# A change to a kernel

A Trainium2 kernel in Tile for eight cores. Each change is traced through the code before it is run; then its result is given, and at the end why.

## The inputs

From the reference program:

~~~python
kernel_name = 'mk_adj_seq_d1_adj_r2_a7f8b7'
~~~

The reference program's inputs, by name, type and shape, before any split over the cores:

~~~text
x: bfloat16 [8, 1024, 256]
adj: bfloat16 [8, 1024, 1024]
L0_gnn_Wq: bfloat16 [256, 256]
L0_gnn_bq: bfloat16 [256]
L0_gnn_Wk: bfloat16 [256, 256]
L0_gnn_bk: bfloat16 [256]
L0_gnn_Wv: bfloat16 [256, 256]
L0_gnn_bv: bfloat16 [256]
L0_gnn_Wo: bfloat16 [256, 256]
L0_gnn_bo: bfloat16 [256]
L0_gnn_gamma: bfloat16 [256]
L0_gnn_beta: bfloat16 [256]
~~~

## The kernel

This version passes the check below.

~~~python
import math
import concourse.bass as bass
from concourse import mybir
from concourse.libnrt import ArmIdentity, PhysicalAddress, get_dma_mask_from_physical
from concourse.masks import make_identity
BF = mybir.dt.bfloat16
F32 = mybir.dt.float32
AF = mybir.ActivationFunctionType
OP = mybir.AluOpType
N, D, H, DK = 1024, 256, 8, 32
NT = N // 128
CH = [(0, 2), (2, 2), (4, 2), (6, 1), (7, 1)]
SCALE = 1.0 / math.sqrt(DK)
LOGICAL = [ArmIdentity(k, n=128).logical for k in range(128)]
def input_shard_spec():
    b = ("core_a", "core_b", "hbm")
    return {"x": (b, None, None), "adj": (b, None, None)}
def kernel(tc, ins, outs):
    nc = tc.nc
    x, adj, out = ins["x"][:, :, :], ins["adj"][:, :, :], outs[0][:, :, :]
    W = {k: ins["L0_gnn_W" + k][:, :] for k in "qkvo"}
    B = {k: ins["L0_gnn_b" + k][:] for k in "qkvo"}
    with (
        tc.tile_pool(name="const", bufs=1) as cp,
        tc.tile_pool(name="work", bufs=6) as wp,
        tc.tile_pool(name="small", bufs=4) as sp,
        tc.tile_pool(name="ps_s", bufs=3, space=bass.MemoryType.PSUM) as ps_s,
        tc.tile_pool(name="ps_o", bufs=1, space=bass.MemoryType.PSUM) as ps_o,
        tc.tile_pool(name="ps_m", bufs=1, space=bass.MemoryType.PSUM) as ps_m,
    ):
        ident = cp.tile([128, 128], BF, name="ident")
        make_identity(nc, ident[:])
        xr = x[0].rearrange("(p t) d -> p t d", t=NT)
        ar = adj[0].rearrange("(p t) k -> p t k", t=NT)
        xs = [cp.tile([128, 2, D], BF, name=f"xs{i}") for i in range(4)]
        wn = {k: cp.tile([128, 2, D], BF, name=f"wn_{k}") for k in "qkvo"}
        adjn = [cp.tile([128, nt, N], BF, name=f"adjn{c}") for c, (_, nt) in enumerate(CH)]
        bqk = cp.tile([4, 128], BF, name="bqk")
        bv2 = cp.tile([2, 128], BF, name="bv2")
        bo = cp.tile([1, D], BF, name="bo")
        gb = cp.tile([128, 2, D], BF, name="gb")
        def load_x(eng, i):
            eng.dma_start(xs[i][:], xr[:, 2 * i : 2 * i + 2, :])
        def load_w(eng, k):
            eng.dma_start(wn[k][:], W[k].rearrange("(a p) d -> p a d", p=128))
        def load_adj(eng, c):
            t0, nt = CH[c]
            eng.dma_start(adjn[c][:], ar[:, t0 : t0 + nt, :])
        load_x(nc.sync, 0)
        load_w(nc.scalar, "k")
        load_w(nc.sync, "q")
        nc.scalar.dma_start(bqk[0:2, :], B["q"].rearrange("(g p) -> g p", p=128))
        nc.scalar.dma_start(bqk[2:4, :], B["k"].rearrange("(g p) -> g p", p=128))
        load_x(nc.sync, 1)
        load_x(nc.sync, 2)
        load_x(nc.sync, 3)
        load_w(nc.sync, "v")
        load_adj(nc.sync, 0)
        load_adj(nc.sync, 1)
        load_w(nc.sync, "o")
        nc.sync.dma_start(bv2[:], B["v"].rearrange("(g p) -> g p", p=128))
        nc.sync.dma_start(bo[:], B["o"].unsqueeze(0))
        nc.sync.dma_start(gb[:, 0, :], ins["L0_gnn_gamma"][:].unsqueeze(0).to_broadcast([128, D]))
        nc.sync.dma_start(gb[:, 1, :], ins["L0_gnn_beta"][:].unsqueeze(0).to_broadcast([128, D]))
        for c in range(2, len(CH)):
            load_adj(nc.sync, c)
        one = cp.tile([128, 128], BF, name="one")
        nc.vector.memset(one[:], 1.0)
        mhalf = cp.tile([128, 2], F32, name="mhalf")
        nc.vector.memset(mhalf[:], -0.5)
        warm = sp.tile([128, 1], F32, name="warm")
        nc.scalar.activation(warm[:], mhalf[:, 0:1], AF.Exp)
        wT = {k: cp.tile([128, 2, D], BF, name=f"wT_{k}") for k in "qkvo"}
        xT = cp.tile([128, 2, N], BF, name="xT")
        qT = cp.tile([128, 2, N], BF, name="qT")
        kT = cp.tile([128, 2, N], BF, name="kT")
        v_sb = cp.tile([128, NT, H, DK + 1], BF, name="v_sb")
        nc.vector.memset(v_sb[:, :, :, DK : DK + 1], 1.0)
        adjT = [cp.tile([128, NT, nt, 128], BF, name=f"adjT{c}") for c, (_, nt) in enumerate(CH)]
        bT = cp.tile([128, 4], F32, name="bT")
        bvT = cp.tile([128, 2], BF, name="bvT")
        brow = cp.tile([1, D], BF, name="brow")
        onat = [cp.tile([128, nt, 2, 128], BF, name=f"onat{c}") for c, (_, nt) in enumerate(CH)]
        oT = [cp.tile([128, 2, nt * 128], BF, name=f"oT{c}") for c, (_, nt) in enumerate(CH)]
        ysb = [cp.tile([128, nt, D], BF, name=f"ysb{c}") for c, (_, nt) in enumerate(CH)]
        recv = [cp.tile([128, 8, nt * D], BF, name=f"recv{c}") for c, (_, nt) in enumerate(CH)]
        outv = out.rearrange("r (p t) d -> p r t d", t=NT)
        S_, V_ = nc.scalar, nc.vector
        LAST = len(CH) - 1
        fins = {}
        def ps(pool, shape, dt):
            if pool == "s":
                return ps_s.tile(shape, dt, name="s_ps", tag="s")
            if pool == "o":
                return ps_o.tile(shape, dt, name="o_ps", tag="o")
            return ps_m.tile(shape, dt, name="m_ps", tag="m")
        def evict(eng, dst, src, bias=None):
            if eng is nc.scalar:
                if bias is None:
                    nc.scalar.copy(dst, src)
                else:
                    nc.scalar.activation(dst, src, AF.Identity, bias=bias)
            elif bias is None:
                nc.vector.tensor_copy(dst, src)
            else:
                nc.vector.tensor_scalar(dst, src, bias, None, op0=OP.add)
        def w_mm(pt, k, gs):
            for a in range(2):
                for n, g in enumerate(gs):
                    nc.tensor.transpose(
                        pt[:, a, n * 128 : (n + 1) * 128], wn[k][:, g, a * 128 : (a + 1) * 128], ident[:]
                    )
        def x_mm(pt, i):
            for a in range(2):
                for j in range(2):
                    nc.tensor.transpose(
                        pt[:, a, j * 128 : (j + 1) * 128], xs[i][:, j, a * 128 : (a + 1) * 128], ident[:]
                    )
        def proj_mm(pp, k, g, i):
            for a in range(2):
                nc.tensor.matmul(
                    pp, wT[k][:, a, g * 128 : (g + 1) * 128], xT[:, a, i * 256 : (i + 1) * 256], start=(a == 0), stop=(a == 1)
                )
        def w_step(k, pool="m"):
            pt = ps(pool, [128, 2, 256], BF)
            w_mm(pt, k, [0, 1])
            return lambda: evict(V_, wT[k][:], pt[:])
        def wkq1_step():
            pt = ps("m", [128, 2, 2, 128], BF)
            w_mm(pt[:, 0], "k", [1])
            w_mm(pt[:, 1], "q", [1])
            def ev():
                evict(V_, wT["k"][:, :, 128:256], pt[:, 0])
                evict(V_, wT["q"][:, :, 128:256], pt[:, 1])
            return ev
        def p_step(k, g, pairs, pool="m"):
            pp = ps(pool, [128, len(pairs) * 256], F32)
            for n, i in enumerate(pairs):
                proj_mm(pp[:, n * 256 : (n + 1) * 256], k, g, i)
            dst = (kT if k == "k" else qT)[:, g, pairs[0] * 256 : (pairs[-1] + 1) * 256]
            col = (2 if k == "k" else 0) + g
            return lambda: evict(V_, dst, pp[:], bias=bT[:, col : col + 1])
        def v_step(i, pool="m"):
            pp = ps(pool, [128, 2, D], F32)
            for j in range(2):
                for a in range(2):
                    nc.tensor.matmul(
                        pp[:, j, :], xT[:, a, (2 * i + j) * 128 : (2 * i + j + 1) * 128], wT["v"][:, a, :],
                        start=(a == 0), stop=(a == 1),
                    )
            return lambda: evict(
                V_, v_sb[:, 2 * i : 2 * i + 2, :, 0:DK], pp[:].rearrange("p t (h d) -> p t h d", h=H)
            )
        def brow_step():
            pt = ps("m", [128, 2], BF)
            nc.tensor.transpose(pt[:], bv2[:], ident[0:2, 0:2])
            nc.vector.tensor_copy(bvT[:], pt[:])
            pb = ps("m", [1, D], F32)
            for a in range(2):
                nc.tensor.matmul(pb[:], bvT[:, a : a + 1], wT["o"][:, a, :], start=(a == 0), stop=False)
            nc.tensor.matmul(pb[:], one[0:1, 0:1], bo[:], start=False, stop=True)
            return lambda: evict(V_, brow[:], pb[:])
        def adj_step(c, hf, pool="m"):
            nt = CH[c][1]
            nj = 8 // nt
            pt = ps(pool, [128, nj, nt, 128], BF)
            src = adjn[c][:].rearrange("p t (k j) -> p t j k", j=NT)
            for j in range(nj):
                for t in range(nt):
                    nc.tensor.transpose(pt[:, j, t, :], src[:, t, hf * nj + j, :], ident[:])
            return lambda: nc.vector.tensor_scalar(
                adjT[c][:, hf * nj : hf * nj + nj, :, :], pt[:], 1e-8, None, op0=OP.max
            )
        def o_step(c, gs):
            nt = CH[c][1]
            pt = ps("m", [128, len(gs), nt, 128], BF)
            for n, g in enumerate(gs):
                for t in range(nt):
                    nc.tensor.transpose(pt[:, n, t, :], onat[c][:, t, g, :], ident[:])
            return lambda: evict(
                V_, oT[c][:, gs[0] : gs[-1] + 1, :], pt[:].rearrange("p g t q -> p g (t q)")
            )
        def y_step(c):
            t0, nt = CH[c]
            py = ps("m", [128, nt, D], F32)
            for t in range(nt):
                tt = t0 + t
                nc.tensor.matmul(py[:, t, :], ident[:], xs[tt // 2][:, tt % 2, :], start=True, stop=False)
                nc.tensor.matmul(py[:, t, :], one[0:1, 0:128], brow[:], start=False, stop=False)
                for g in range(2):
                    nc.tensor.matmul(
                        py[:, t, :], oT[c][:, g, t * 128 : (t + 1) * 128], wT["o"][:, g, :],
                        start=False, stop=(g == 1),
                    )
            def ev():
                st = sp.tile([128, nt, 6], F32, name="st")
                mv = sp.tile([128, nt, 2], F32, name="mv")
                rs = sp.tile([128, nt], F32, name="rs")
                z = sp.tile([128, nt, D], F32, name="z")
                for t in range(nt):
                    nc.vector.bn_stats(st[:, t, :], py[:, t, :])
                for t in range(nt):
                    nc.vector.bn_aggr(mv[:, t, :], st[:, t, :])
                nc.vector.tensor_scalar(rs[:], mv[:, :, 1], 1e-5, None, op0=OP.add)
                nc.gpsimd.tensor_tensor(rs[:], rs[:], mhalf[:, 0:nt], op=OP.pow)
                for t in range(nt):
                    nc.vector.scalar_tensor_tensor(
                        z[:, t, :], py[:, t, :], mv[:, t, 0:1], gb[:, 0, :], op0=OP.subtract, op1=OP.mult
                    )
                def fin():
                    for t in range(nt):
                        nc.vector.scalar_tensor_tensor(
                            ysb[c][:, t, :], z[:, t, :], rs[:, t : t + 1], gb[:, 1, :], op0=OP.mult, op1=OP.add
                        )
                fins[c] = fin
            return ev
        with tc.collective(
            replica_groups=[list(range(8))], shared_outs=[r[:] for r in recv], sems=len(CH)
        ) as cc:
            def exchange(c):
                t0, nt = CH[c]
                for arm in tc.SwitchCoreId([mybir.EngineType.Pool, mybir.EngineType.SP], n=128):
                    me = arm.logical % 8
                    base = int(arm) // 8 * 8
                    zero = next(PhysicalAddress.from_phys(k) for k in range(base, base + 8) if LOGICAL[k] % 8 == 0)
                    if me:
                        cc.remote_dma(
                            recv[c][:, me, :],
                            ysb[c][:].rearrange("p t d -> p (t d)"),
                            remote_sem=cc.sems[c],
                            pid=zero.pnc,
                            routing_id=zero.rid,
                            dma_engine_mask=get_dma_mask_from_physical(arm.pa.phys, zero.phys),
                        )
                    else:
                        total = sum(
                            bin(get_dma_mask_from_physical(k, zero.phys)).count("1")
                            for k in range(base, base + 8)
                            if k != zero.phys
                        )
                        if c == 0:
                            cc.wait_entry_barrier(synchronizes=[recv[0][:]])
                        cc.wait_inc(cc.sems[c], total, acquire=[recv[c][:]])
                        nc.sync.dma_start(outv[:, 0, t0 : t0 + nt, :], ysb[c][:])
                        nc.sync.dma_start(
                            outv[:, 1:8, t0 : t0 + nt, :],
                            recv[c][:, 1:8, :].rearrange("p r (t d) -> p r t d", t=nt),
                        )
            bats = []
            for c, (t0, nt) in enumerate(CH):
                for g in range(2):
                    nb = 2 * nt
                    bats += [(c, g, i, nb) for i in range(nb)]
            n = len(bats)
            sps, pes, pms, ops = {}, {}, {}, {}
            def score(b):
                c, g, i, nb = bats[b]
                t0, nt = CH[c]
                nk = NT // nb
                s = [ps("s", [128, 2, nk, nt * 128], F32) for _ in range(2)]
                for k2 in range(nk):
                    kt = i * nk + k2
                    for h in range(4):
                        r = h * DK
                        nc.tensor.matmul(
                            s[h // 2][:, h % 2, k2, :],
                            kT[r : r + DK, g, kt * 128 : (kt + 1) * 128],
                            qT[r : r + DK, g, t0 * 128 : (t0 + nt) * 128],
                            start=True,
                            stop=True,
                        )
                sps[b] = s
            def soft(b):
                pes[b] = wp.tile([128, 4, 512], BF, name="pe")
                s = sps.pop(b)
                for pr in range(2):
                    nc.scalar.activation(
                        pes[b][:, 2 * pr : 2 * pr + 2, :],
                        s[pr][:].rearrange("p h k q -> p h (k q)"),
                        AF.Exp,
                        scale=SCALE,
                    )
            def mask(b, eng, lo, hi):
                c, g, i, nb = bats[b]
                nt = CH[c][1]
                nk = NT // nb
                if b not in pms:
                    pms[b] = wp.tile([128, 4, nk, nt * 128], BF, name="pm")
                eng.tensor_tensor(
                    pms[b][:, lo:hi].rearrange("p h k q -> p h (k q)"),
                    pes[b][:, lo:hi, :],
                    adjT[c][:, i * nk : (i + 1) * nk, :, :]
                    .rearrange("p k t q -> p (k t q)")
                    .unsqueeze(1)
                    .to_broadcast([128, hi - lo, 512]),
                    op=OP.mult,
                )
            def pv(b):
                c, g, i, nb = bats[b]
                nt = CH[c][1]
                nk = NT // nb
                if i == 0:
                    ops[c, g] = ps("o", [128, nt, 4, DK + 1], F32)
                o, pm = ops[c, g], pms[b]
                for h in range(4):
                    for k2 in range(nk):
                        kt = i * nk + k2
                        for t in range(nt):
                            nc.tensor.matmul(
                                o[:, t, h, :],
                                pm[:, h, k2, t * 128 : (t + 1) * 128],
                                v_sb[:, kt, g * 4 + h, :],
                                start=(i == 0 and k2 == 0 and h == 0 and t == 0),
                                stop=(i == nb - 1 and k2 == nk - 1 and h == 3 and t == nt - 1),
                                skip_group_check=True,
                            )
            def norm(b):
                c, g, i, nb = bats[b]
                nt = CH[c][1]
                if i == nb - 1:
                    o = ops[c, g]
                    rc = sp.tile([128, nt, 4, 1], F32, name="rc")
                    nc.vector.reciprocal(rc[:], o[:, :, :, DK : DK + 1])
                    nc.vector.tensor_tensor(
                        onat[c][:, :, g, :].rearrange("p t (h d) -> p t h d", h=4),
                        o[:, :, :, 0:DK],
                        rc[:].to_broadcast([128, nt, 4, DK]),
                        op=OP.mult,
                    )
            ET = mybir.EngineType
            with tc.manual_schedule(engines={ET.PE, ET.DVE, ET.Activation, ET.Pool}):
                wu = ps("m", [128, 512], F32)
                for _ in range(16):
                    nc.tensor.matmul(wu[:, 0:128], one[:], one[:], start=True, stop=True)
                wx = ps("s", [128, 2, 2, 512], BF)
                w_mm(wx[:, 0, :, 0:128], "k", [0])
                x_mm(wx[:, 1, :, 0:256], 0)
                w_mm(wx[:, 0, :, 128:256], "q", [0])
                evict(V_, wT["k"][:, :, 0:128], wx[:, 0, :, 0:128])
                evict(S_, xT[:, :, 0:256], wx[:, 1, :, 0:256])
                evict(V_, wT["q"][:, :, 0:128], wx[:, 0, :, 128:256])
                x1 = ps("o", [128, 2, 256], BF)
                x_mm(x1, 1)
                evict(S_, xT[:, :, 256:512], x1[:])
                bp = ps("m", [128, 4], BF)
                nc.tensor.transpose(bp[:], bqk[:], ident[0:4, 0:4])
                nc.vector.tensor_copy(bT[:], bp[:])
                kq = ps("s", [128, 2, 512], F32)
                proj_mm(kq[:, 0, 0:256], "k", 0, 0)
                proj_mm(kq[:, 1, 0:256], "q", 0, 0)
                evict(V_, kT[:, 0, 0:256], kq[:, 0, 0:256], bias=bT[:, 2:3])
                evict(S_, qT[:, 0, 0:256], kq[:, 1, 0:256], bias=bT[:, 0:1])
                x2 = ps("s", [128, 2, 2, 512], BF)
                x_mm(x2[:, 0, :, 0:256], 2)
                x_mm(x2[:, 0, :, 256:512], 3)
                evict(V_, xT[:, :, 512:1024], x2[:, 0, :, 0:512])
                score(0)
                p_step("k", 0, [1])()
                w_mm(x2[:, 1, :, 0:256], "v", [0, 1])
                evict(V_, wT["v"][:], x2[:, 1, :, 0:256])
                A, C = {}, {}
                A[0] = [lambda: p_step("k", 0, [2, 3], "o")]
                C[0] = [lambda: adj_step(0, 0)]
                A[1] = [lambda: v_step(0, "o"), wkq1_step]
                C[1] = [lambda: adj_step(0, 1, "o")]
                A[2] = [lambda: p_step("k", 1, [0, 1]), lambda: p_step("q", 1, [0, 1], "o")]
                C[2] = [lambda: v_step(1)]
                A[3] = [lambda: v_step(2, "o"), lambda: p_step("k", 1, [2, 3])]
                C[3] = [lambda: v_step(3, "o")]
                A[4] = [lambda: p_step("q", 0, [1])]
                A[5] = [lambda: adj_step(1, 0)]
                A[6] = [lambda: adj_step(1, 1)]
                A[7] = [lambda: w_step("o")]
                C[7] = [brow_step]
                A[8] = [lambda: p_step("q", 0, [2, 3])]
                C[8] = [lambda: p_step("q", 1, [2, 3])]
                PV = {4: [0, 1], 5: [2, 3], 6: [4]}
                nxt = 5
                for w in range(7, n + 2):
                    PV[w] = []
                    while nxt <= w - 2 and nxt < n and len(PV[w]) < 2:
                        PV[w].append(nxt)
                        nxt += 1
                def put(d, w, f):
                    d.setdefault(w, []).append(f)
                post, mid = {}, {}
                f = 0
                for c, (t0, nt) in enumerate(CH):
                    nb = 2 * nt
                    if c > 1:
                        put(A, f - 3, lambda c=c: adj_step(c, 0))
                        if nt == 2:
                            put(A, f - 1, lambda c=c: adj_step(c, 1))
                    if c < LAST:
                        put(A, f + 2 * nb + 2, lambda c=c: o_step(c, [0, 1]))
                        put(C, f + 2 * nb + 2, lambda c=c: y_step(c))
                        post[f + 2 * nb + 3] = lambda c=c: (fins[c](), exchange(c))
                    else:
                        put(A, f + nb + 2, lambda c=c: o_step(c, [0]))
                    f += 2 * nb
                def dmask(b):
                    if b < n - 1:
                        mask(b, nc.vector, 2 if pool2(b) else 1, 4)
                    else:
                        mask(b, nc.vector, 2, 4)
                def pool2(b):
                    return b % 2 == 1 and 4 < b < n - 3
                for w in range(n + 2):
                    if w < n:
                        soft(w)
                    evs = [fn() for fn in A.get(w, [])]
                    if evs:
                        evs.pop(0)()
                    if 1 <= w <= n:
                        dmask(w - 1)
                    for e in evs:
                        e()
                    pvs = PV.get(w, [])
                    for b in pvs[:1]:
                        pv(b)
                        norm(b)
                    if w + 1 < n:
                        score(w + 1)
                    for fn in C.get(w, []):
                        fn()()
                    for b in pvs[1:]:
                        pv(b)
                        norm(b)
                    if w < n - 1:
                        mask(w, nc.gpsimd, 0, 2 if pool2(w) else 1)
                    elif w == n - 1:
                        mask(w, nc.vector, 0, 2)
                    if w in post:
                        post[w]()
                o_step(LAST, [1])()
                y_step(LAST)()
                fins[LAST]()
                exchange(LAST)
~~~

## The check

Each version is built for the chip and then run in the instruction-level simulator with its race detector on. The run must end, and the outputs must be finite and agree with the reference within bounds. A version can fail by a data race, a semaphore race, a deadlock, NaN or inf, wrong values, a read of memory that it has not written, or a refusal by the build. The simulator fills memory that was never written with NaN and refuses most reads of bytes that still belong to an earlier tile. Tile gives a tile its slot at its first write; tiles of one tag take their slots in the order in which the code first writes them, while other ready work may be reordered; a deadlock over slots is found when the kernel is built. The race detector takes semaphore waits and drains, with what follows from them, as order. Queue order serves between TensorE's matmuls and transposes, except in the row-tile case below; on another engine it does not order a compute instruction's write after an earlier compute instruction's read, whatever the distance. It also counts as data races, when nothing orders them, two engines on one PSUM bank and 32-partition quadrant, reads included; two matmuls from different row tiles of one tiling mode into one bank and quadrant; and two Pool instructions in which different Q7 cores both read or both write the same 16 partitions, the cores being counted from each operand's start partition. A wait on an engine's compute instruction covers its earlier compute instructions. Most reads of SBUF or PSUM bytes last written under another tensor's name are refused, padding included.

## Change 1, to the kernel above

~~~diff
--- before.py
+++ after.py
@@ -47,8 +47,8 @@
             t0, nt = CH[c]
             eng.dma_start(adjn[c][:], ar[:, t0 : t0 + nt, :])
         load_x(nc.sync, 0)
-        load_w(nc.scalar, "k")
-        load_w(nc.sync, "q")
+        nc.scalar.dma_start(wn["k"][:, 0, :], W["k"][0:128, :])
+        nc.sync.dma_start(wn["q"][:, 0, :], W["q"][0:128, :])
         nc.scalar.dma_start(bqk[0:2, :], B["q"].rearrange("(g p) -> g p", p=128))
         nc.scalar.dma_start(bqk[2:4, :], B["k"].rearrange("(g p) -> g p", p=128))
         load_x(nc.sync, 1)
@@ -56,6 +56,8 @@
         load_x(nc.sync, 3)
         load_w(nc.sync, "v")
         load_adj(nc.sync, 0)
+        nc.sync.dma_start(wn["k"][:, 1, :], W["k"][128:256, :])
+        nc.sync.dma_start(wn["q"][:, 1, :], W["q"][128:256, :])
         load_adj(nc.sync, 1)
         load_w(nc.sync, "o")
         nc.sync.dma_start(bv2[:], B["v"].rearrange("(g p) -> g p", p=128))
@@ -171,49 +173,55 @@
             return lambda: nc.vector.tensor_scalar(
                 adjT[c][:, hf * nj : hf * nj + nj, :, :], pt[:], 1e-8, None, op0=OP.max
             )
-        def o_step(c, gs):
+        def o_step(c, gs, pool="m"):
             nt = CH[c][1]
-            pt = ps("m", [128, len(gs), nt, 128], BF)
+            pt = ps(pool, [128, len(gs), nt, 128], BF)
             for n, g in enumerate(gs):
                 for t in range(nt):
                     nc.tensor.transpose(pt[:, n, t, :], onat[c][:, t, g, :], ident[:])
             return lambda: evict(
                 V_, oT[c][:, gs[0] : gs[-1] + 1, :], pt[:].rearrange("p g t q -> p g (t q)")
             )
-        def y_step(c):
+        pys = {}
+        def y_res(c, pool="m"):
             t0, nt = CH[c]
-            py = ps("m", [128, nt, D], F32)
+            py = pys[c] = ps(pool, [128, nt, D], F32)
             for t in range(nt):
                 tt = t0 + t
-                nc.tensor.matmul(py[:, t, :], ident[:], xs[tt // 2][:, tt % 2, :], start=True, stop=False)
-                nc.tensor.matmul(py[:, t, :], one[0:1, 0:128], brow[:], start=False, stop=False)
-                for g in range(2):
+                nc.tensor.matmul(py[:, t, :], ident[:], xs[tt // 2][:, tt % 2, :], start=(t == 0), stop=False,
+                                 skip_group_check=True)
+                nc.tensor.matmul(py[:, t, :], one[0:1, 0:128], brow[:], start=False, stop=False, skip_group_check=True)
+        def y_proj(c, gs):
+            nt = CH[c][1]
+            for t in range(nt):
+                for g in gs:
                     nc.tensor.matmul(
-                        py[:, t, :], oT[c][:, g, t * 128 : (t + 1) * 128], wT["o"][:, g, :],
-                        start=False, stop=(g == 1),
-                    )
-            def ev():
-                st = sp.tile([128, nt, 6], F32, name="st")
-                mv = sp.tile([128, nt, 2], F32, name="mv")
-                rs = sp.tile([128, nt], F32, name="rs")
-                z = sp.tile([128, nt, D], F32, name="z")
-                for t in range(nt):
-                    nc.vector.bn_stats(st[:, t, :], py[:, t, :])
-                for t in range(nt):
-                    nc.vector.bn_aggr(mv[:, t, :], st[:, t, :])
-                nc.vector.tensor_scalar(rs[:], mv[:, :, 1], 1e-5, None, op0=OP.add)
-                nc.gpsimd.tensor_tensor(rs[:], rs[:], mhalf[:, 0:nt], op=OP.pow)
+                        pys[c][:, t, :], oT[c][:, g, t * 128 : (t + 1) * 128], wT["o"][:, g, :],
+                        start=False, stop=(g == 1), skip_group_check=True,
+                    )
+        def y_ln(c):
+            nt = CH[c][1]
+            py = pys[c]
+            st = sp.tile([128, nt, 6], F32, name="st")
+            mv = sp.tile([128, nt, 2], F32, name="mv")
+            rs = sp.tile([128, nt], F32, name="rs")
+            z = sp.tile([128, nt, D], F32, name="z")
+            for t in range(nt):
+                nc.vector.bn_stats(st[:, t, :], py[:, t, :])
+            for t in range(nt):
+                nc.vector.bn_aggr(mv[:, t, :], st[:, t, :])
+            nc.vector.tensor_scalar(rs[:], mv[:, :, 1], 1e-5, None, op0=OP.add)
+            nc.gpsimd.tensor_tensor(rs[:], rs[:], mhalf[:, 0:nt], op=OP.pow)
+            for t in range(nt):
+                nc.vector.scalar_tensor_tensor(
+                    z[:, t, :], py[:, t, :], mv[:, t, 0:1], gb[:, 0, :], op0=OP.subtract, op1=OP.mult
+                )
+            def fin():
                 for t in range(nt):
                     nc.vector.scalar_tensor_tensor(
-                        z[:, t, :], py[:, t, :], mv[:, t, 0:1], gb[:, 0, :], op0=OP.subtract, op1=OP.mult
-                    )
-                def fin():
-                    for t in range(nt):
-                        nc.vector.scalar_tensor_tensor(
-                            ysb[c][:, t, :], z[:, t, :], rs[:, t : t + 1], gb[:, 1, :], op0=OP.mult, op1=OP.add
-                        )
-                fins[c] = fin
-            return ev
+                        ysb[c][:, t, :], z[:, t, :], rs[:, t : t + 1], gb[:, 1, :], op0=OP.mult, op1=OP.add
+                    )
+            fins[c] = fin
         with tc.collective(
             replica_groups=[list(range(8))], shared_outs=[r[:] for r in recv], sems=len(CH)
         ) as cc:
@@ -332,24 +340,27 @@
                 wu = ps("m", [128, 512], F32)
                 for _ in range(16):
                     nc.tensor.matmul(wu[:, 0:128], one[:], one[:], start=True, stop=True)
-                wx = ps("s", [128, 2, 2, 512], BF)
-                w_mm(wx[:, 0, :, 0:128], "k", [0])
-                x_mm(wx[:, 1, :, 0:256], 0)
-                w_mm(wx[:, 0, :, 128:256], "q", [0])
-                evict(V_, wT["k"][:, :, 0:128], wx[:, 0, :, 0:128])
-                evict(S_, xT[:, :, 0:256], wx[:, 1, :, 0:256])
-                evict(V_, wT["q"][:, :, 0:128], wx[:, 0, :, 128:256])
+                wk0 = ps("s", [128, 2, 128], BF)
+                w_mm(wk0, "k", [0])
+                evict(V_, wT["k"][:, :, 0:128], wk0[:])
+                x0 = ps("s", [128, 2, 256], BF)
+                x_mm(x0, 0)
+                evict(S_, xT[:, :, 0:256], x0[:])
+                wq0 = ps("s", [128, 2, 128], BF)
+                w_mm(wq0, "q", [0])
+                evict(V_, wT["q"][:, :, 0:128], wq0[:])
                 x1 = ps("o", [128, 2, 256], BF)
                 x_mm(x1, 1)
-                evict(S_, xT[:, :, 256:512], x1[:])
                 bp = ps("m", [128, 4], BF)
                 nc.tensor.transpose(bp[:], bqk[:], ident[0:4, 0:4])
                 nc.vector.tensor_copy(bT[:], bp[:])
-                kq = ps("s", [128, 2, 512], F32)
-                proj_mm(kq[:, 0, 0:256], "k", 0, 0)
-                proj_mm(kq[:, 1, 0:256], "q", 0, 0)
-                evict(V_, kT[:, 0, 0:256], kq[:, 0, 0:256], bias=bT[:, 2:3])
-                evict(S_, qT[:, 0, 0:256], kq[:, 1, 0:256], bias=bT[:, 0:1])
+                kp = ps("s", [128, 256], F32)
+                proj_mm(kp[:], "k", 0, 0)
+                qp = ps("s", [128, 256], F32)
+                proj_mm(qp[:], "q", 0, 0)
+                evict(V_, kT[:, 0, 0:256], kp[:], bias=bT[:, 2:3])
+                evict(S_, qT[:, 0, 0:256], qp[:], bias=bT[:, 0:1])
+                evict(V_, xT[:, :, 256:512], x1[:])
                 x2 = ps("s", [128, 2, 2, 512], BF)
                 x_mm(x2[:, 0, :, 0:256], 2)
                 x_mm(x2[:, 0, :, 256:512], 3)
@@ -383,21 +394,27 @@
                         nxt += 1
                 def put(d, w, f):
                     d.setdefault(w, []).append(f)
-                post, mid = {}, {}
+                D1, D2 = {}, {}
                 f = 0
                 for c, (t0, nt) in enumerate(CH):
                     nb = 2 * nt
                     if c > 1:
-                        put(A, f - 3, lambda c=c: adj_step(c, 0))
+                        put(A, f - (3 if c == LAST else 2), lambda c=c: adj_step(c, 0))
                         if nt == 2:
                             put(A, f - 1, lambda c=c: adj_step(c, 1))
-                    if c < LAST:
-                        put(A, f + 2 * nb + 2, lambda c=c: o_step(c, [0, 1]))
-                        put(C, f + 2 * nb + 2, lambda c=c: y_step(c))
-                        post[f + 2 * nb + 3] = lambda c=c: (fins[c](), exchange(c))
-                    else:
-                        put(A, f + nb + 2, lambda c=c: o_step(c, [0]))
+                    e = f + 2 * nb + 1
+                    if c < LAST - 1:
+                        put(C, e + 1, lambda c=c: put(D1, e_of[c] + 2, o_step(c, [0, 1])))
+                        put(C, e + 2, lambda c=c: y_res(c))
+                        put(C, e + 3, lambda c=c: y_proj(c, [0, 1]))
+                        put(D2, e + 4, lambda c=c: y_ln(c))
+                        put(D2, e + 5, lambda c=c: (fins[c](), exchange(c)))
                     f += 2 * nb
+                e_of = {}
+                f = 0
+                for c, (t0, nt) in enumerate(CH):
+                    e_of[c] = f + 4 * nt + 1
+                    f += 4 * nt
                 def dmask(b):
                     if b < n - 1:
                         mask(b, nc.vector, 2 if pool2(b) else 1, 4)
@@ -405,16 +422,19 @@
                         mask(b, nc.vector, 2, 4)
                 def pool2(b):
                     return b % 2 == 1 and 4 < b < n - 3
-                for w in range(n + 2):
-                    if w < n:
-                        soft(w)
+                for w in range(n):
+                    soft(w)
                     evs = [fn() for fn in A.get(w, [])]
+                    for fn in D1.get(w, []):
+                        fn()
                     if evs:
                         evs.pop(0)()
-                    if 1 <= w <= n:
+                    if w:
                         dmask(w - 1)
                     for e in evs:
                         e()
+                    for fn in D2.get(w, []):
+                        fn()
                     pvs = PV.get(w, [])
                     for b in pvs[:1]:
                         pv(b)
@@ -422,17 +442,32 @@
                     if w + 1 < n:
                         score(w + 1)
                     for fn in C.get(w, []):
-                        fn()()
+                        e = fn()
+                        if e:
+                            e()
                     for b in pvs[1:]:
                         pv(b)
                         norm(b)
                     if w < n - 1:
                         mask(w, nc.gpsimd, 0, 2 if pool2(w) else 1)
-                    elif w == n - 1:
-                        mask(w, nc.vector, 0, 2)
-                    if w in post:
-                        post[w]()
-                o_step(LAST, [1])()
-                y_step(LAST)()
-                fins[LAST]()
-                exchange(LAST)
+                p, l = LAST - 1, LAST
+                o_step(p, [0, 1], "s")()
+                y_res(p, "s")
+                y_res(l)
+                y_proj(p, [0, 1])
+                mask(n - 1, nc.vector, 0, 2)
+                dmask(n - 2)
+                pv(n - 2)
+                mask(n - 1, nc.vector, 2, 4)
+                o_step(l, [0], "s")()
+                pv(n - 1)
+                y_proj(l, [0])
+                norm(n - 1)
+                y_ln(p)
+                o_step(l, [1], "s")()
+                y_proj(l, [1])
+                fins[p]()
+                exchange(p)
+                y_ln(l)
+                fins[l]()
+                exchange(l)
~~~

### Trace

1. Hunks in order.
- Loads: `wn["k"]` and `wn["q"]` go in as two halves, `[:, 0, :]` early and `[:, 1, :]` after `load_adj(nc.sync, 0)`.
- `o_step` gains `pool`. `y_step` becomes `y_res`, `y_proj`, `y_ln`, with `start=(t == 0)`.
- Prologue: `wx` and `kq` become `wk0`, `x0`, `wq0`, `kp`, `qp`, all tag s. The `x1` eviction moves to VectorE.
- Schedule: `D1`, `D2` and `e_of` replace `post`. The `adj_step` windows move.
- Loop: `range(n)`, and `C` results are tested before being called.
- Tail: hand-written for chunks 3 and 4.

2. Loads. The old form `"(a p) d -> p a d"` puts rows 0..127 at a=0 and rows 128..255 at a=1. The new slices `W["k"][0:128, :]` and `[128:256, :]` match. The first readers, `w_mm(wk0, "k", [0])` and `w_mm(wq0, "q", [0])`, touch index 0 only. Index 1 is read by `wkq1_step` in `A[1]`, and its writer is traced earlier, so Tile orders that read.

3. Prologue slots. Tag s has 3 slots of 4096 bytes (2 banks each): 6 banks, plus o and m, is 8. `wk0`, `x0`, `wq0` take three slots. `kp` waits for the `wk0` eviction (VectorE), `qp` for `x0` (ScalarE), `x2` for `wq0` (VectorE). Could VectorE wait on a later PE instruction? Its order is wk0, wq0, bT, kp, x1, x2, and PE produces wk0, x0, wq0, x1, bp, kp, qp, x2. Each eviction needs only earlier PE work. `score(0)` takes the slots of kp and qp while x2 keeps its own. x2 is last read by the `wT["v"]` eviction, before window 0's `score(1)`. No cycle arises.

4. Are all bytes read there written? `wk0` is [128, 2, 128], and the `w_mm` transposes fill both a. `x0` and `x1` receive four transposes each, and `kp[:]` and `qp[:]` are 256 full columns. kp (VectorE) and qp (ScalarE) lie in different slots, hence different banks. The o bank of x1 is freed by its VectorE read before `p_step(..., "o")` in `A[0]`.

5. Windows. nb is 4, 4, 4, 2, 2, f is 0, 8, 16, 24, 28, and n = 32. e = f + 2nb + 1 gives 9, 17, 25 for c = 0, 1, 2. From w = 7 on, `PV[w]` is [w-2]. Batch 7 runs at w=9, 15 at 17 and 23 at 25, each followed by `norm`. `o_step` comes at 10, 18, 26, so `onat` is complete.

6. Tag m, one slot. For c=0: transposes in `C[10]`, eviction in `D1[11]`, `y_res` in `C[11]`, `y_proj` in `C[12]`, `y_ln` in `D2[13]`. The `evs` list runs before `D1`, so could an `A` entry want m before the eviction is traced? `adj_step` sits in A at 14, 15 (c=2), 22 (c=3) and 25 (c=4), while the D1 windows are 11, 19, 27. Window 14 follows `y_ln(0)` at 13, 22 follows `y_ln(1)` at 21, and 25 precedes the transposes at 26. No overlap exists, and `fins` reads z and rs rather than py.

7. Names. `e_of` is assigned after the lambdas but before the loop that calls them, and `c=c` binds c. `put` inserts at w+1 during w, so the entry is found. `y_res`, `y_proj` and `put` return None, which `if e:` admits.

8. adjT timing. `adj_step(2, 1)` at 15 precedes the Pool mask of batch 16. c=3 has nt=1, nj=8, so one call at 22 covers all eight blocks before batch 24. c=4 at 25 precedes batch 28.

9. Accumulation. py is nt*256 fp32, at most 2048 bytes: one bank. Only t=0 has `start`. By the Trainium skill's PSUM page the first-matmul flag clears the bits of the whole bank over the written quadrants, and a later matmul without it overwrites where bits are clear. At t=1 `ident` x `xs` therefore overwrites, then brow and both g add. No later start hits that bank before `y_ln`, since m or the s slot is held. With the old per-t starts, t=0 was already finished when t=1 cleared; now t=0 is still open, and the single start is what keeps its sum.

10. Row tiles in that bank: the `ident` product has K=128, `one[0:1]` has K=1 at partition 0, and `oT` has K=128. No second row position of one mode enters py. The s bank of `y_res(p, "s")` held `score` outputs from rows 0..96, but its reuse waits for the ScalarE read, which waited for those matmuls.

11. Loop end. At w=31: `soft(31)`, `dmask(30)`, `pv(29)`, `norm(29)`. Batch 29 is (4, g=0, i=1), so `onat[4]` g=0 exists. The tail calls `dmask(n - 2)`, which is `dmask(30)` again. Is that harmful? Batch 30 is even, so `mask(30, nc.vector, 1, 4)` rewrites the same values from `pes[30]`, still held (6 slots, last allocation 31). The only reader, `pv(30)`, comes after. Pool wrote heads 0:1, a disjoint range. Redundant but harmless.

12. Batch 31: heads 0:2 and then 2:4 are masked on VectorE before `pv(31)`. `pv(30)` opens `ops[4,1]` in o after `norm(29)` has read `ops[4,0]`. `norm(30)` is absent, but i=0 makes it a no-op. `norm(31)` fills g=1 before `o_step(l, [1], "s")`.

13. Tail slots in s: o_p, y_p, o_l0, o_l1. o_p and o_l0 are evicted at once, and y_p lives until `y_ln(p)`, which is traced before o_l1. The scores of 30 and 31 are read by `soft` earlier. Three slots suffice, and every release is issued before the waiting write. `y_res(l)` takes m after `y_ln(2)` at w=29.

14. Chunk 4's sum: `y_proj(l, [0])` reads `oT[4][:, 0]`, `[1]` follows its own eviction, and `y_ln(l)` comes after both. Chunk 3 gets `o_step`, `y_res`, `y_proj`, `y_ln`, `fins`, `exchange`.

15. Pool and exchange. `pow` waits for the VectorE `rs`, and `fin` for `pow`. `exchange` follows at 14, 22, 30, then in the tail: order 0 to 4, so c == 0 still runs the entry barrier first. Pool's mask of that window now follows the exchange. VectorE's `fin` needs nothing from that later mask, so no loop closes. Pool operands all start at partition 0. `rs` and `z` have four slots and live one or two windows.

16. Weighing. No certain or possible fault was found. The riskiest new access is the two-column-group accumulation in py, closed by `start=(t == 0)` with the whole-bank clear; next is the single m slot, closed by the window arithmetic of step 6. The forecast is that the run ends with correct values.

Verdict before the run: it passes the check (chance of passing: 88 in 100).

### Result

The version passed the check.

## Why change 1 passed

A near version deadlocked:

~~~text
concourse.bass_interp.DeadlockException: Deadlock detected!
Tile m_ps_815 (needed by I-816, InstMatmult from kernel.py::172) is waiting for a slot of tag 'm' of pool 'ps_m' (bufs=1); all of that tag's slots are held by m_ps_769.
If the tiles on a line above must be live at the same time, raise bufs= for their tag or give some of them another tag.
Core 0, ins I-817, InstMatmult from kernel.py::172 deadlocked waiting for instruction I-816, InstMatmult from kernel.py::172 to start in instruction I-817
Core 0, ins I-818, InstMatmult from kernel.py::172 deadlocked waiting for instruction I-817, InstMatmult from kernel.py::172 to start in instruction I-818
[cut]
~~~

From that version to this one:

~~~diff
--- before.py
+++ after.py
@@ -400,5 +400,5 @@
                     nb = 2 * nt
                     if c > 1:
-                        put(A, f - 3, lambda c=c: adj_step(c, 0))
+                        put(A, f - (3 if c == LAST else 2), lambda c=c: adj_step(c, 0))
                         if nt == 2:
                             put(A, f - 1, lambda c=c: adj_step(c, 1))
~~~

The riskiest place is tag `m`, which has one slot. In manual schedule each listed engine keeps the traced order. `y_res` takes the slot for `pys[c]`, and only the `py` reads in `y_ln` free it.

For chunk 0, e = 9, so `y_res` runs in `C[11]`, `y_proj` in `C[12]` and `y_ln` in `D2[13]`. Within a window, `evs = [fn() for fn in A.get(w, [])]` and `evs.pop(0)()` come before the `D2` loop.

The near version put `adj_step(2, 0)` at f - 3 = 13. Its transposes wanted `m` while `py` held it, and its VectorE eviction was traced ahead of the `y_ln` reads that would free the slot. The message names tag `m`, bufs=1 and kernel.py::172. The hunk header that starts at line 173 with the return of `adj_step` puts that line at its transpose. The holder `m_ps_769` is likely chunk 0's `py`; the message does not say what it is. Window 21 has the same clash for chunk 3 (not run).

`f - (3 if c == LAST else 2)` gives 14 and 22, after `y_ln` at 13 and 21. Chunk 4 stays at 25, before `C[26]`. The rule that decides is the order in the code plus the slot wait shown in the message.

The trace in hindsight. Step 6 decides it: it notes that the A entries run first in a window and places `adj_step` at 14, 15, 22 and 25 against `y_ln` at 13 and 21. Recounted, these hold, and they are one window away from the near version's deadlock. Steps 3, 12 and 13 on slots, and 9 on the single `start=(t == 0)`, recount correctly too. The pass settles for the simulator that the repeated `dmask(30)` in step 11, the accumulation in step 9 and the exchange order in step 15 do no harm; it settles none of them for the chip.

To carry over. When work is moved between windows of a manual schedule with a single-slot PSUM tag, list for each window who takes the slot and who frees it, in traced order, since a taker whose eviction is traced ahead of the freeing read on the same engine deadlocks at build.
